# A change to a kernel

A Trainium2 kernel in Tile. Each change is traced through the code before it is run; then its result is given, and at the end why.

## The inputs

From the reference program:

~~~python
kernel_name = 'mk_adaln_attn_ffn_d2_seqx_r8_0fa919'
~~~

The reference program's inputs, by name, type and shape:

~~~text
x: float32 [16, 128, 128]
cond_8: float32 [16, 8]
L0_cond_skill_gate: float32 [8, 128, 512]
L0_cond_skill_up: float32 [8, 128, 512]
L0_cond_skill_down: float32 [8, 512, 128]
L0_cond_shared_gate: float32 [128, 512]
L0_cond_shared_up: float32 [128, 512]
L0_cond_shared_down: float32 [512, 128]
L0_attn_key_in: float32 [256, 4, 128]
L0_attn_value_in: float32 [256, 4, 128]
L0_attn_ln_g: float32 [128]
L0_attn_ln_b: float32 [128]
L0_attn_Wu: float32 [256, 128]
L0_attn_bu: float32 [256]
L0_attn_Wv: float32 [256, 128]
L0_attn_bv: float32 [256]
L0_attn_Wb: float32 [128, 128]
L0_attn_bb: float32 [128]
L0_attn_qqw: float32 [128]
L0_attn_qqb: float32 [128]
L0_attn_qkw: float32 [128]
L0_attn_qkb: float32 [128]
L0_attn_lqw: float32 [128]
L0_attn_lqb: float32 [128]
L0_attn_lkw: float32 [128]
L0_attn_lkb: float32 [128]
L0_attn_Wo: float32 [128, 256]
L0_attn_bo: float32 [128]
L0_attn_w_rel: float32 [127]
L0_cond2_W_base: float32 [128, 128]
L0_cond2_b_base: float32 [128]
L0_cond2_As: float32 [8, 16, 128]
L0_cond2_Bs: float32 [8, 128, 16]
L0_ffn_w_gate: float32 [384, 128]
L0_ffn_w_up: float32 [384, 128]
L0_ffn_w_down: float32 [128, 384]
L1_cond_weight: float32 [8, 128, 128]
L1_cond_mask: float32 [128, 128]
L1_cond_bias: float32 [128]
L1_attn_weight_q: float32 [128, 128]
L1_attn_weight_k: float32 [128, 128]
L1_attn_weight_v: float32 [128, 128]
L1_attn_theta: float32 [128]
L1_cond2_W_up: float32 [8, 256, 128]
L1_cond2_b_up: float32 [8, 256]
L1_cond2_W_gate: float32 [8, 256, 128]
L1_cond2_b_gate: float32 [8, 256]
L1_cond2_W_down: float32 [8, 128, 256]
L1_cond2_b_down: float32 [8, 128]
L1_ffn_sim_matrix: float32 [128, 16]
L1_ffn_gates: float32 [16]
L1_ffn_q_proj: float32 [16, 128, 128]
L1_ffn_k_proj: float32 [16, 128, 128]
L1_ffn_v_proj: float32 [16, 128, 128]
L1_ffn_o_proj: float32 [16, 128, 128]
~~~

## The kernel

This version passes the check below. Parts that the changes do not touch are left out, as marked.

~~~python
import math
from contextlib import ExitStack
import numpy as np
import concourse.bass as bass
import concourse.tile as tile
from concourse import mybir
from concourse.bass import ds
from concourse.masks import make_identity
from concourse._compat import with_exitstack
F32 = mybir.dt.float32
F32R = mybir.dt.float32r
I32 = mybir.dt.int32
I16 = mybir.dt.int16
U16 = mybir.dt.uint16
U32 = mybir.dt.uint32
AF = mybir.ActivationFunctionType
ALU = mybir.AluOpType
AX = mybir.AxisListType
P = 128
NB = 16
NT = 2048
NBLK = 4
BIG = 1.0e30
def bc(ap, shape):
    return ap.broadcast_to(shape)
def f32(ap):
    return ap.bitcast(F32)
@with_exitstack
def tile_kernel(ctx: ExitStack, tc: tile.TileContext, a: dict, out: bass.AP):
    WB = 12
# ... lines 31 to 37 stand in the diff
    const = ctx.enter_context(pool("const"))
    psp = ctx.enter_context(tc.tile_pool(name="psp", bufs=5, space=bass.MemoryType.PSUM))
    n_ps = [0]
    def ps(tag="mm", bufs=4):
        n_ps[0] += 1
        return psp.tile([P, 512], F32, tag=tag, name=f"{tag}_{n_ps[0]}", bufs=bufs)
    def acc():
        return ps("acc", 3)
    def aux():
        return ps("aux", 1)
    def mm(o, lhsT, rhs, start=True, stop=True):
        nc.tensor.matmul(o, lhsT=lhsT, rhs=rhs, start=start, stop=stop)
    def mm3(o, W, X, start=True, stop=True):
        mm(o, W[0], X[0], start, False)
        mm(o, W[0], X[1], False, False)
        mm(o, W[1], X[0], False, stop)
    def copy(eng, dst, src):
        if eng is nc.scalar:
            nc.scalar.copy(dst, src)
        elif eng is nc.gpsimd:
            nc.gpsimd.tensor_scalar(dst, src, 1.0, 1.0, ALU.mult, ALU.mult)
        else:
            nc.vector.tensor_copy(dst, src)
    def split(hi, lo, src, eng_hi, eng_lo):
        copy(eng_hi, hi, src)
        eng_lo.tensor_tensor(lo, src, f32(hi), ALU.subtract)
    V, S, G = nc.vector, nc.scalar, nc.gpsimd
    def blks(i):
        return slice(i * 512, i * 512 + 512)
    def toks(b):
        return slice(b * P, b * P + P)
    xT = const.tile([P, NT], F32, name="xT")
    ck = const.tile([P, 160], F32, name="ck")
    cb = ck[:, 0:128].rearrange("p (b e) -> p b e", b=NB)
    kc = ck[:, 128:144]
    acols = const.tile([P, 17], F32, name="acols")
    ident = const.tile([P, P], F32, name="ident")
    ones = const.tile([P, P], F32, name="ones")
    sel = const.tile([1, 2, NB], I32, name="sel")
    wsel = const.tile([P, 2, NB], F32, name="wsel")
    (LNG, LNB, BU0, BU1, BB, BO, QW, QB, QWS, QBS, KW, KB, KWS, KBS, CB2, L1B, THETA) = range(17)
    def col(i):
        return acols[:, i:i + 1]
    pL = ctx.enter_context(pool("pL", "right"))
    wbt = pL.tile([P, NB, P], F32, name="wbt")
    a1 = pL.tile([P, 3, P], F32, name="a1")
    dmat = pL.tile([P, P], F32, name="dmat")
    Mh = pL.tile([P, P], F32R, name="Mh")
    Ml = pL.tile([P, P], F32R, name="Ml")
    sim = pL.tile([P, 16], F32, name="sim")
    gb = pL.tile([P, 16], F32, name="gb")
    half = pL.tile([P, 16], F32, name="half")
    pC_cm = pool("pC")
    pC = pC_cm.__enter__()
    fwh = {n: pC.tile([P, 3, P], F32R if n != "down" else F32, name=f"fh_{n}") for n in ("up", "gate", "down")}
    fwl = {n: pC.tile([P, 3, P], F32R, name=f"fl_{n}") for n in ("up", "gate")}
    wb = pC.tile([P, NB, P], F32, name="wb")
    pB_cm = pool("pB")
    pB = pB_cm.__enter__()
    atok = pB.tile([P, NB, P], F32, name="atok")
    awh = pB.tile([P, 640], F32R, name="awh")
    awl = pB.tile([P, 640], F32R, name="awl")
    awo = pB.tile([P, 256], F32, name="awo")
    xnh = pB.tile([P, NT], F32R, name="xnh")
    xnl = pB.tile([P, NT], F32R, name="xnl")
    rq = pB.tile([P, 16, P], F32, tag="big", name="rq", bufs=2)
    rk = pB.tile([P, 16, P], F32, tag="big", name="rk", bufs=2)
    bm = pB.tile([P, P], F32, name="bm")
    bvb = pB.tile([P, 256], F32, name="bvb")
    tabs = [pB.tile([P, 16], F32, name=f"tC{i}") for i in range(2)]
    st = pB.tile([P, NB, 6], F32, name="st")
    mv = pB.tile([P, NB, 2], F32, name="mv")
    var = pB.tile([P, NB], F32, name="var")
    rstd = pB.tile([P, NB], F32, name="rstd")
    mhalf = pB.tile([P, NB], F32, name="mhalf")
    pA_cm = pool("pA")
    pA = pA_cm.__enter__()
# ... lines 115 to 117 left out
    nc.sync.dma_start(out=ck, in_=a["condk"].partition_broadcast(P))
    nc.scalar.dma_start(out=xT[:, blks(0)], in_=a["xT"][:, blks(0)])
    raws = []
    for k in range(4):
        raw = pA.tile([P, 2, P], F32, tag="raw", name=f"raw{k}", bufs=4)
        nc.sync.dma_start(out=raw.rearrange("p g i -> p (g i)"), in_=a["sw"][:, k * 256:(k + 1) * 256])
        raws.append(raw)
    nc.sync.dma_start(out=sw, in_=a["sw"][:, 1024:1536])
    nc.gpsimd.dma_start(out=acols, in_=a["acols"])
    nc.gpsimd.dma_start(out=gb, in_=a["gates"].partition_broadcast(P))
    make_identity(nc, ident)
    rt = pA
    B8 = [P, NB, 8]
    k8 = kc[:, 0:8].unsqueeze(1).broadcast_to(B8)
    k8m = ck[:, 144:152].unsqueeze(1).broadcast_to(B8)
    def first_argmax(v, nm):
        m = rt.tile([P, NB, 1], F32, name=f"m_{nm}")
        V.tensor_reduce(m, v, AX.X, ALU.max)
        eq = rt.tile(B8, F32, name=f"eq_{nm}")
        V.tensor_tensor(eq, v, m.broadcast_to(B8), ALU.is_equal)
        t = rt.tile(B8, F32, name=f"t_{nm}")
        V.scalar_tensor_tensor(t, eq, -100.0, k8, ALU.mult, ALU.add)
        ix = rt.tile([P, NB, 1], F32, name=f"ix_{nm}")
        V.tensor_reduce(ix, t, AX.X, ALU.min)
        return m, ix
    m1, i1 = first_argmax(cb, "r1")
    V.tensor_scalar(sel[0:1, 0, :], i1[0:1, :, 0], 100.0, None, ALU.add)
    oh = rt.tile(B8, F32, name="oh")
    V.tensor_tensor(oh, k8m, i1.broadcast_to(B8), ALU.is_equal)
    cb2 = rt.tile(B8, F32, name="cb2")
    V.scalar_tensor_tensor(cb2, oh, -BIG, cb, ALU.mult, ALU.add)
    m2, i2 = first_argmax(cb2, "r2")
    V.tensor_scalar(sel[0:1, 1, :], i2[0:1, :, 0], 100.0, None, ALU.add)
    def split_raw(k):
        S.copy(swh[:, k, :, :], raws[k])
        V.tensor_tensor(swl[:, k, :, :], raws[k], f32(swh[:, k, :, :]), ALU.subtract)
    def split_x(blk):
        xh = pA.tile([P, 512], F32R, tag="xh", name=f"xh{blk}", bufs=2)
        xl = pA.tile([P, 512], F32R, tag="xl", name=f"xl{blk}", bufs=2)
        split(xh, xl, xT[:, blks(blk)], V, V)
        return xh, xl
    x0 = split_x(0)
    for k in range(4):
        split_raw(k)
    def shared(blk, X):
        hs = []
        for k in range(4):
            pg = ps()
            pu = ps()
            mm3(pg, (swh[:, k, 0, :], swl[:, k, 0, :]), X)
            mm3(pu, (swh[:, k, 1, :], swl[:, k, 1, :]), X)
            g = pA.tile([P, 512], F32, tag="g", name=f"g{blk}_{k}", bufs=3)
            S.activation(g, pg, AF.Gelu_apprx_tanh)
            h = pA.tile([P, 512], F32, tag="hs", name=f"hs{blk}_{k}", bufs=8)
            V.tensor_tensor(h, pu, g, ALU.mult)
            hs.append(h)
        return hs
    rw = rt.tile(B8, F32, name="rw")
    V.tensor_tensor(rw, cb, m1.broadcast_to(B8), ALU.subtract)
    S.activation(rw, rw, AF.Exp)
    th = rt.tile([P, 1], F32, name="th")
    S.activation(th, col(THETA), AF.Exp, scale=0.0)
    S.activation(gb, gb, AF.Exp, scale=-1.0)
    V.tensor_scalar(gb, gb, 1.0, None, ALU.add)
    V.reciprocal(gb, gb)
    rsum = rt.tile([P, NB, 1], F32, name="rsum")
    V.tensor_reduce(rsum, rw, AX.X, ALU.add)
    V.reciprocal(rsum, rsum)
    V.tensor_tensor(rw, rw, rsum.broadcast_to(B8), ALU.mult)
    w1 = rt.tile([P, NB, 1], F32, name="w1")
    V.tensor_reduce(w1, rw, AX.X, ALU.max)
    rw2 = rt.tile(B8, F32, name="rw2")
    V.scalar_tensor_tensor(rw2, oh, -2.0, rw, ALU.mult, ALU.add)
    w2 = rt.tile([P, NB, 1], F32, name="w2")
    V.tensor_reduce(w2, rw2, AX.X, ALU.max)
    den = rt.tile([P, NB, 1], F32, name="den")
    V.tensor_tensor(den, w1, w2, ALU.add)
    V.reciprocal(den, den)
    SC = 1.0 / 12.0
    for s, w in enumerate((w1, w2)):
        V.tensor_tensor(w, w, den, ALU.mult)
        part = rt.tile([P, NB, 1], F32, name=f"part{s}")
        V.tensor_scalar(part, w, 1.0 - SC, None, ALU.mult)
# ... lines 201 to 320 stand in the diff
            mm(pg[:, k * P:(k + 1) * P], w[:, k * P:(k + 1) * P], xT[:, toks(b)])
        for k in range(4):
# ... lines 323 to 356 stand in the diff
        dst_l = gview(xnl)[:, :, bs, :]
        (V.tensor_copy if n == 1 else S.copy)(dst_h, src)
# ... lines 359 to 382 stand in the diff
    pwl = pW.tile([P, 48, P], F32R, name="pwl")
    def load_pw(i, src0, hi, lo, p, eng):
        t = p.tile([P, 4, P], F32, tag="pst", name=f"pst{src0}_{i}", bufs=2)
        c0 = src0 + i * 512
# ... lines 387 to 402 stand in the diff
            for h in range(2):
                gs = toks(g2 * 2 + h)
                mm3(pv[:, h * 256:(h + 1) * 256], (xnh[:, gs], xnl[:, gs]), (awh[:, 384:640], awl[:, 384:640]))
            v = pb2.tile([P, 2, 256], F32, tag="v", name=f"v{g2}", bufs=8)
# ... lines 407 to 412 stand in the diff
                for ll in range(4):
                    l = l4 * 4 + ll
                    mm(pr[:, toks(ll)], R[:, l, :], gview(base)[:, :, l, :])
                ls = slice(l4 * 4, l4 * 4 + 4)
# ... lines 417 to 422 stand in the diff
            for gg in range(4):
                gs = toks(blk * 4 + gg)
                mm(psc[:, toks(gg)], kT[:, gs], qT[:, gs])
            t = pb2.tile([P, 4, P], F32, tag="t", name=f"t{blk}")
# ... lines 427 to 451 stand in the diff
    ru = pD.tile([P, 3, NT], F32, name="ru")
    amax = pD.tile([P, 4], F32, name="amax")
    xqh = pD.tile([P, NT], F32R, tag="xqh", name="xqh")
    xql = pD.tile([P, NT], F32R, tag="xql", name="xql")
    rg = pD.tile([P, 3, NT], F32, name="rg")
    yT = rg[:, 0, :]
    QM = 1.0 / 32767.0
    iq = pD.tile([P, P], F32, name="iq")
    G.tensor_scalar(iq, ident, QM, 1.0, ALU.mult, ALU.mult)
    def allmax(m, nm, between=None):
        r = pD.tile([P, 1], F32, name=f"r_{nm}")
        V.tensor_reduce(r, m, AX.X, ALU.max)
        pr = aux()
        mm(pr[:, 0:P], r.broadcast_to([P, P]), iq)
        if between:
            between()
        t = pD.tile([P, 1], F32, name=f"t1_{nm}")
        V.tensor_reduce(t, pr[:, 0:P], AX.X, ALU.max)
        return t
    idle = pD.tile([P, P], F32, name="idle")
    G.memset(idle, 0.0)
    def keep_clock(n, v=None):
        pi = ps()
        for i in range(n):
            if v is None:
                mm(pi[:, 0:P], idle, idle)
            else:
                mm(pi, idle, v)
    def qscale(t, f, nm):
        k = pD.tile([P, 1], F32, name=f"k_{nm}")
        s = pD.tile([P, 1], F32, name=f"s_{nm}")
        V.reciprocal(k, t)
# ... lines 484 to 486 left out
        else:
            f12 = pD.tile([P, 1], F32, name=f"f12_{nm}")
# ... lines 489 to 492 left out
    gq = pD.tile([P, 3, NT], I16, name="gq")
    uq = pD.tile([P, 3, NT], I16, name="uq")
# ... lines 495 to 498 left out
    tiles = [(k, blk) for k in range(3) for blk in range(NBLK)]
    wide = [(k, slice(h * 1024, h * 1024 + 1024)) for h in range(2) for k in range(3)]
    def absmax(o, v):
        V.tensor_reduce(o, v, AX.X, ALU.max, apply_absolute_value=True)
    with tc.manual_schedule(engines=MANUAL):
        for blk in range(NBLK):
            py = ps()
            for bb in range(4):
                b = blk * 4 + bb
                mm(py[:, bb * P:(bb + 1) * P], wb[:, b, :], xT[:, toks(b)])
            S.activation(yT[:, blks(blk)], py, AF.Identity, bias=col(CB2))
            absmax(amax[:, blk:blk + 1], yT[:, blks(blk)])
# ... lines 511 to 513 left out
        S.activation(warm, ones[:, 0:1], AF.Sigmoid)
        xqs = []
        def quant_x(blk):
            xqs.append(pD.tile([P, 512], I16, tag="ia", name=f"xq{blk}", bufs=3))
            V.tensor_scalar(xqs[blk], yT[:, blks(blk)], r1, None, ALU.mult)
            S.copy(xqh[:, blks(blk)], xqs[blk])
        def quant_x_low(blk):
            V.tensor_tensor(xql[:, blks(blk)], xqs[blk], f32(xqh[:, blks(blk)]), ALU.subtract)
        raw = [None] * 24
        def first_mm(n):
            k, blk = tiles[n % 12]
            nm = "gate" if n < 12 else "up"
            raw[n] = ps() if n % 7 < 4 else acc()
            mm3(raw[n], (fwh[nm][:, k, :], fwl[nm][:, k, :]), (xqh[:, blks(blk)], xql[:, blks(blk)]))
        def first_copy(n):
            k, blk = tiles[n % 12]
            S.copy((rg if n < 12 else ru)[:, k, blks(blk)], raw[n])
# ... lines 531 to 548 left out
        for n in range(4, 16):
# ... lines 550 to 552 left out
            else:
                tg = allmax(mcol[:, 0, :], "gate", between=lambda: (first_max(12), first_copy(12)))
                sg, kg = qscale(tg, s1, "gate")
# ... lines 556 to 558 left out
        def do_gq(i):
            k, sl = wide[i]
            G.tensor_scalar(gq[:, k, sl], rg[:, k, sl], kg, 1.0, ALU.mult, ALU.mult)
# ... lines 562 to 565 left out
        def do_sgq(i):
            sgq = pD.tile([P, 1024], U16, tag="ib", name=f"sgq{i}", bufs=4)
            G.tensor_scalar(sgq, sgts[i], 65536.0, 1.0, ALU.mult, ALU.mult)
# ... lines 569 to 591 left out
        su, ku = qscale(allmax(mcol[:, 1, :], "up", between=lambda: do_p(0)), s1, "up")
# ... lines 593 to 600 left out
        au01 = pD.tile([P, 2, NT], I16, tag="xqh", name="au01")
        au2 = pD.tile([P, 2, NT], I16, tag="xql", name="au2")
        au = [au01[:, 0, :], au01[:, 1, :], au2[:, 0, :]]
        for i in range(6):
            k, sl = wide[i]
            S.activation(au[k][:, sl], ru[:, k, sl], AF.Abs, scale=ku)
            G.tensor_scalar(uq[:, k, sl], ru[:, k, sl], ku, 1.0, ALU.mult, ALU.mult)
        s2, kp = qscale(allmax(mcol[:, 2, 0:6], "p"), sgf, "p")
        V.tensor_tensor(sgu, s2, su, ALU.mult)
        parts = [(k, slice(h * 512, h * 512 + 512)) for k in range(2) for h in range(2)] + wide[2:]
        for i, (k, sl) in enumerate(parts):
            w = sl.stop - sl.start
            ag = pD.tile([P, 1024], I16, tag="ib", name=f"ag{i}", bufs=4)
            S.activation(ag[:, 0:w], rg[:, k, sl], AF.Abs, scale=kp)
            G.tensor_scalar(gq[:, k, sl], rg[:, k, sl], kp, 1.0, ALU.mult, ALU.mult)
# ... lines 616 to 621 left out
    def last(blk, po):
        sl = blks(blk)
        for k in range(3):
            oq = pD.tile([P, 512], I16, tag="ia", name=f"oq{blk}_{k}", bufs=3)
            V.scalar_tensor_tensor(oq, gq[:, k, sl], ko, uq[:, k, sl], ALU.mult, ALU.mult)
            of = pD.tile([P, 512], F32, tag="of", name=f"of{blk}_{k}", bufs=3)
            S.copy(of, oq)
            mm(po, fwh["down"][:, k, :], of, k == 0, k == 2)
        V.scalar_tensor_tensor(xT[:, sl], po, so, xT[:, sl], ALU.mult, ALU.add)
    for blk in range(NBLK):
# ... lines 632 to 648 left out
    def e1(blk):
        sl = blks(blk)
        pcx = ps()
        for bb in range(4):
# ... lines 653 to 656 left out
        S.activation(cT, pcx, AF.Identity, bias=col(L1B))
# ... lines 658 to 662 left out
        for bb in range(4):
# ... lines 664 to 673 left out
        for bb in range(4):
# ... lines 675 to 679 left out
        po = ps()
        for bb in range(4):
# ... lines 682 to 684 left out
        for bb in range(4):
# ... lines 686 to 692 left out
            for k in range(2):
                s_ = pE.tile([P, P], F32, tag="s2", name=f"s2_{b}_{k}", bufs=2)
# ... lines 695 to 704 left out
    def route(blk):
# ... lines 706 to 709 left out
        for bb in range(4):
# ... lines 711 to 713 left out
        def rtile(shape, nm, dt=F32):
            return pE.tile(shape, dt, tag="r_" + nm, name=f"r_{nm}{blk}", bufs=1)
        nrm = rtile([P, 4], "nrm")
# ... lines 717 to 725 left out
        for bb in range(4):
# ... lines 727 to 754 left out
        for bb in range(4):
# ... lines 756 to 760 left out
    def qkv(blk, between):
        sl = blks(blk)
        pq, pk, pv = acc(), acc(), acc()
# ... lines 764 to 778 left out
        S.activation(q, pq, AF.Copy, scale=RS)
        V.tensor_copy(k, pk)
        S.copy(vT, pv)
        return q, k, vT
    def attend(blk, q, k, vT, n, ps_, share):
        psc = ps_()
        pvt = ps_()
        for bb in range(4):
            mm(psc[:, toks(bb)], q[:, toks(bb)], k[:, toks(bb)])
        for bb in range(4):
            nc.tensor.transpose(pvt[:, toks(bb)], vT[:, toks(bb)], ident)
        v = pE.tile([P, 512], F32, tag="cm", bufs=2, name=f"vv{blk}")
        nm = pE.tile([P, 4], F32, tag="nm", name=f"nm{blk}")
# ... lines 792 to 797 left out
        pieces = [range(b0, b0 + n) for b0 in range(0, 4, n)]
        pets, pos = [], []
        for pc in pieces:
            bs = slice(pc[0], pc[0] + n)
            V.tensor_reduce(nm[:, bs], psc[:, pc[0] * P:(pc[0] + n) * P].rearrange("p (b s) -> p b s", b=n),
                            AX.X, ALU.max, negate=True)
            for bb in pc:
                S.activation(es[:, bb, :], psc[:, toks(bb)], AF.Exp, bias=nm[:, bb:bb + 1],
                             accum_out=sm[:, bb:bb + 1])
            if pc[0] == 0:
                S.copy(v, pvt)
            V.reciprocal(sm[:, bs], sm[:, bs])
            V.tensor_tensor(wn[:, bs, :], wr_[blk][:, bs, :], sm[:, bs].unsqueeze(2).broadcast_to([P, n, 16]), ALU.mult)
            pet = ps_()
            for bb in pc:
                nc.tensor.transpose(pet[:, toks(bb)], es[:, bb, :], ident)
            sl = slice(pc[0] * P, (pc[0] + n) * P)
            S.copy(eT[:, sl], pet[:, sl])
            poT = ps_()
            for bb in pc:
                mm(poT[:, toks(bb)], v[:, toks(bb)], eT[:, toks(bb)])
            S.copy(oh_[:, sl], poT[:, sl])
            V.tensor_tensor(ol_[:, sl], poT[:, sl], f32(oh_[:, sl]), ALU.subtract)
        px = ps_()
        for bb in range(4):
            nc.tensor.transpose(px[:, toks(bb)], xT[:, toks(blk * 4 + bb)], ident)
        ac = pE.tile([P, 4, P], F32, tag="ac", name=f"ac{blk}", bufs=2)
        S.copy(ac, px.rearrange("p (b c) -> p b c", b=4))
        ac2 = pE.tile([P, 4, P], F32, tag="ac2", name=f"ac2{blk}") if share else None
        def group(bb, e4):
            def f():
                py = ps()
                es_ = slice(e4 * 4, e4 * 4 + 4)
                mm3(py, (oh_[:, toks(bb)], ol_[:, toks(bb)]),
                    (poh[:, es_, :].rearrange("p e c -> p (e c)"), pol[:, es_, :].rearrange("p e c -> p (e c)")))
                wcol = lambda e: wn[:, bb, e4 * 4 + e:e4 * 4 + e + 1]
                for e in range(4):
                    if share and e == 3 and e4 < 3:
                        t = ac2[:, bb, :]
                        if e4 > 0:
                            t = pE.tile([P, P], F32, tag="act", name=f"act{blk}_{bb}_{e4}", bufs=3)
                        S.activation(t, py[:, toks(e)], AF.Copy, scale=wcol(e))
                        if e4 > 0:
                            G.tensor_tensor(ac2[:, bb, :], ac2[:, bb, :], t, ALU.add)
                    else:
                        V.scalar_tensor_tensor(ac[:, bb, :], py[:, toks(e)], wcol(e), ac[:, bb, :], ALU.mult, ALU.add)
                if share and e4 == 3:
                    V.tensor_tensor(ac[:, bb, :], ac[:, bb, :], ac2[:, bb, :], ALU.add)
                if e4 == 3:
                    nc.sync.dma_start(out=out[toks(blk * 4 + bb), :], in_=ac[:, bb, :])
# ... lines 848 to 859 left out
    for i in range(4):
        load_pw(i, 48 * P, poh, pol, pE, G)
# ... lines 862 to 866 left out
    for blk in range(NBLK):
        last = blk == NBLK - 1
# ... lines 869 to 871 left out
        todo = attend(blk, *qkv_, 2 if last else 4, acc if last else ps, last)
# ... lines 873 to 876 left out
def layouts(i):
    T = lambda m: np.ascontiguousarray(np.asarray(m).T)
    g = {k: np.asarray(v) for k, v in i.items()}
    o = {}
    o["xT"] = T(g["x"].reshape(NT, P))
# ... lines 882 to 884 left out
    def pack(gate, up, down):
        return np.concatenate([gate, up, down.reshape(4, P, P).transpose(1, 0, 2).reshape(P, 512)], axis=1)
    o["ew"] = np.stack([pack(g["L0_cond_skill_gate"][e], g["L0_cond_skill_up"][e], g["L0_cond_skill_down"][e]) for e in range(8)])
# ... lines 888 to 891 left out
    wo = T(g[p + "Wo"])
    o["aw"] = np.concatenate([T(g[p + "Wb"]), T(g[p + "Wu"]), T(g[p + "Wv"]), wo[:P], wo[P:]], axis=1)
    bu = g[p + "bu"]
    bb = g[p + "bb"]
# ... lines 896 to 901 left out
    o["bv"] = g[p + "bv"].reshape(1, 256)
    l = np.arange(P) // 8
    j = np.arange(P) % 8
    o["wrel"] = g[p + "w_rel"][63 + l[:, None] - l[None, :]]
    keep = (j[:, None] == j[None, :]) & (l[:, None] <= l[None, :])
    o["negm"] = np.where(keep, np.float32(0.0), np.float32(-BIG))
    half = 64
    inv = np.float32(10000.0) ** (-np.arange(half, dtype=np.float32) / np.float32(half))
    sinus = (np.arange(16, dtype=np.float32)[None, :] * inv[:, None]).astype(np.float32)
    s, c = np.sin(sinus), np.cos(sinus)
    o["rope"] = np.concatenate([np.concatenate([c, c]), np.concatenate([-s, s])], axis=1).astype(np.float32)
    p = "L0_cond2_"
    o["c2w"] = np.concatenate([T(g[p + "W_base"]), g[p + "As"].reshape(P, P), g[p + "Bs"].transpose(0, 2, 1).reshape(P, P)], axis=1)
# ... lines 915 to 920 left out
    o["ropem"] = rm.reshape(P, 16 * P)
    o["conder"] = np.repeat(T(c8), 16, axis=0)
    for n in ("up", "gate"):
        o["fw_" + n] = g["L0_ffn_w_" + n].reshape(3, P, P).transpose(1, 0, 2).reshape(P, 384)
    o["fw_down"] = g["L0_ffn_w_down"]
    w = g["L1_cond_weight"].reshape(8, 8, 16, P)
    o["l1w"] = w.transpose(0, 2, 1, 3).reshape(P, 8 * P)
    m = g["L1_cond_mask"].reshape(8, 16, P).transpose(1, 0, 2)
    o["l1m"] = np.broadcast_to(m[None], (8, 16, 8, P)).reshape(P, 8 * P)
    o["condgo"] = np.repeat(T(c8), 16, axis=0)
    o["delta"] = np.tile(np.eye(16, dtype=np.float32), (8, 1))
    p = "L1_attn_"
    o["a1w"] = np.concatenate([T(g[p + "weight_q"]), T(g[p + "weight_k"]), g[p + "weight_v"]], axis=1)
    n = np.arange(P)
    diff = n[None, :] - n[:, None]
    o["dT"] = np.where(diff >= 0, np.float32(0.96875) ** np.maximum(diff, 0).astype(np.float32), np.float32(0.0)).astype(np.float32)
    p = "L1_cond2_"
    wd = g[p + "W_down"].transpose(0, 2, 1).reshape(8, 2, P, P).transpose(0, 2, 1, 3).reshape(8, P, 256)
    bcol = lambda b, k: b.reshape(8, k, P).transpose(0, 2, 1)
    o["e2w"] = np.concatenate([g[p + "W_up"].transpose(0, 2, 1), g[p + "W_gate"].transpose(0, 2, 1), wd,
                               bcol(g[p + "b_up"], 2), bcol(g[p + "b_gate"], 2), bcol(g[p + "b_down"], 1)], axis=2)
    p = "L1_ffn_"
    o["sim"] = g[p + "sim_matrix"]
    o["gates"] = g[p + "gates"].reshape(1, 16)
    o["pw"] = np.concatenate([g[p + f"{n}_proj"].transpose(1, 0, 2).reshape(P, 16 * P) for n in "qkvo"], axis=1)
    return {k: np.ascontiguousarray(v) for k, v in o.items()}
def kernel(**inputs):
    import concourse.bacc as _bacc
    from concourse.bass_utils import run_bass_kernel_spmd as _run
    nc = _bacc.Bacc("TRN2", target_bir_lowering=False, num_devices=1)
    arrays = layouts(inputs)
    aps = {k: nc.dram_tensor(k, v.shape, mybir.dt.from_np(v.dtype), kind="ExternalInput").ap() for k, v in arrays.items()}
    out = nc.dram_tensor("out", (NT, P), F32, kind="ExternalOutput").ap()
    with tile.TileContext(nc, schedule_with_timeline_sim=True) as tc:
# ... lines 955 to 957 stand in the diff
~~~

## The check

Each version is built for the chip and then run in the instruction-level simulator with its race detector on. The run must end, and the outputs must be finite and agree with the reference within bounds. A version can fail by a data race, a semaphore race, a deadlock, NaN or inf, wrong values, a read of memory that it has not written, or a refusal by the build. The simulator fills memory that was never written with NaN and refuses most reads of bytes that still belong to an earlier tile. Tile gives a tile its slot at its first write; tiles of one tag take their slots in the order in which the code first writes them, while other ready work may be reordered; a deadlock over slots is found when the kernel is built.

## Change 1, to the kernel above

~~~diff
--- before.py
+++ after.py
@@ -31,7 +31,7 @@
     E2 = 8
     HOLD = 6
     ET = mybir.EngineType
-    MANUAL = {ET.PE, ET.DVE, ET.Activation, ET.Pool}
+    MANUAL = {ET.PE, ET.DVE, ET.Activation, ET.Pool, ET.SP}
     nc = tc.nc
     def pool(name, side=None):
         return tc.tile_pool(name=name, bufs=1, reuse_waits="tile", side=side)
@@ -201,120 +201,152 @@
         V.scalar_tensor_tensor(wsel[:, s, :].unsqueeze(2), w, SC, part, ALU.mult, ALU.add)
     def gview(t):
         return t.rearrange("c (g l j) -> c g l j", g=16, l=16, j=8)
-    def prep_b(stage):
-        if stage == 0:
-            G.memset(ones, 1.0)
-            G.memset(mhalf, -0.5)
-            nc.gpsimd.dma_start(out=rq.rearrange("p l m -> p (l m)"), in_=a["ropem"])
-            nc.gpsimd.dma_start(out=bvb, in_=a["bv"].partition_broadcast(P))
-            nc.gpsimd.dma_start(out=bm, in_=a["wrel"])
-            ngm = pA.tile([P, P], F32, name="ngm")
-            nc.gpsimd.dma_start(out=ngm, in_=a["negm"])
-            G.tensor_tensor(bm, bm, ngm, ALU.add)
-            rc = pA.tile([P, 32], F32, name="rc")
-            nc.gpsimd.dma_start(out=rc, in_=a["rope"])
-            for tC, b_, bs in ((tabs[0], QB, QBS), (tabs[1], KB, KBS)):
-                V.tensor_scalar(tC, rc[:, 0:16], col(b_), None, ALU.mult)
-                V.scalar_tensor_tensor(tC, rc[:, 16:32], col(bs), tC, ALU.mult, ALU.add)
-        elif stage == 1:
-            V.tensor_scalar(rk, rq, col(KW), None, ALU.mult)
-            V.tensor_scalar(rq, rq, col(QW), None, ALU.mult)
-        else:
-            nc.gpsimd.dma_start(out=awo, in_=a["aw"][:, 640:896])
-            for h in range(2):
-                hs_ = slice(h * 320, h * 320 + 320)
-                t = pA.tile([P, 320], F32, tag="awst", name=f"awst{h}", bufs=2)
-                nc.gpsimd.dma_start(out=t, in_=a["aw"][:, hs_])
-                split(awh[:, hs_], awl[:, hs_], t, V, G)
-    def prep_c():
-        c2 = pA.tile([P, 3, P], F32, name="c2")
-        nc.gpsimd.dma_start(out=c2.rearrange("p k o -> p (k o)"), in_=a["c2w"])
-        cer = pA.tile([P, NB], F32, name="cer")
-        nc.gpsimd.dma_start(out=cer, in_=a["conder"])
+    def loads_b():
+        nc.sync.dma_start(out=rq.rearrange("p l m -> p (l m)"), in_=a["ropem"])
+    def small_loads():
+        nc.sync.dma_start(out=bvb, in_=a["bv"].partition_broadcast(P))
+        nc.sync.dma_start(out=bm, in_=a["wrel"])
+        nc.sync.dma_start(out=ngm, in_=a["negm"])
+        nc.sync.dma_start(out=rc, in_=a["rope"])
+        nc.sync.dma_start(out=cer, in_=a["conder"])
+        nc.sync.dma_start(out=cgo, in_=a["condgo"])
+        nc.sync.dma_start(out=dl, in_=a["delta"])
+        nc.sync.dma_start(out=sim, in_=a["sim"])
+    ngm = pA.tile([P, P], F32, name="ngm")
+    rc = pA.tile([P, 32], F32, name="rc")
+    cer = pA.tile([P, NB], F32, name="cer")
+    cgo = pA.tile([P, NB], F32, name="cgo")
+    dl = pA.tile([P, 16], F32, name="dl")
+    def tables():
+        G.tensor_tensor(bm, bm, ngm, ALU.add)
+        for tC, b_, bs in ((tabs[0], QB, QBS), (tabs[1], KB, KBS)):
+            V.tensor_scalar(tC, rc[:, 0:16], col(b_), None, ALU.mult)
+            V.scalar_tensor_tensor(tC, rc[:, 16:32], col(bs), tC, ALU.mult, ALU.add)
+    def rope_k():
+        V.tensor_scalar(rk, rq, col(KW), None, ALU.mult)
+    def rope_q():
+        V.tensor_scalar(rq, rq, col(QW), None, ALU.mult)
+    awst = {}
+    def load_aw(h):
+        awst[h] = pA.tile([P, 320], F32, tag="awst", name=f"awst{h}", bufs=2)
+        nc.sync.dma_start(out=awst[h], in_=a["aw"][:, h * 320:h * 320 + 320])
+        if h == 1:
+            nc.sync.dma_start(out=awo, in_=a["aw"][:, 640:896])
+    def split_aw(h):
+        hs_ = slice(h * 320, h * 320 + 320)
+        split(awh[:, hs_], awl[:, hs_], awst[h], V, G)
+    c2 = pA.tile([P, 3, P], F32, name="c2")
+    ash = pA.tile([P, P], F32R, name="ash")
+    asl = pA.tile([P, P], F32R, name="asl")
+    bsp = {}
+    def load_c2():
+        nc.sync.dma_start(out=c2.rearrange("p k o -> p (k o)"), in_=a["c2w"])
+    def split_c2():
         V.tensor_scalar(cer, cer, 2.0, None, ALU.mult)
-        ash = pA.tile([P, P], F32R, name="ash")
-        asl = pA.tile([P, P], F32R, name="asl")
-        split(ash, asl, c2[:, 1, :], S, G)
-        for q4 in range(4):
-            b4 = slice(q4 * 4, q4 * 4 + 4)
-            bs = pA.tile([P, 4, P], F32, tag="bs", name=f"bs{q4}")
-            G.tensor_tensor(bs, c2[:, 2, :].unsqueeze(1).broadcast_to([P, 4, P]),
-                            cer[:, b4].unsqueeze(2).broadcast_to([P, 4, P]), ALU.mult)
-            bsh = pA.tile([P, 4, P], F32R, tag="bsh", name=f"bsh{q4}")
-            bsl = pA.tile([P, 4, P], F32R, tag="bsl", name=f"bsl{q4}")
-            split(bsh, bsl, bs, S, G)
-            pw_ = aux()
-            mm3(pw_, (ash, asl), (bsh.rearrange("p b o -> p (b o)"), bsl.rearrange("p b o -> p (b o)")))
-            V.tensor_tensor(wb[:, b4, :], pw_.rearrange("p (b o) -> p b o", b=4),
-                            c2[:, 0, :].unsqueeze(1).broadcast_to([P, 4, P]), ALU.add)
-        for nm in ("gate", "up", "down"):
-            nat = pA.tile([P, 3, 4, 32], F32, tag="nat", name=f"nat_{nm}", bufs=3)
-            nc.gpsimd.dma_start(out=nat.rearrange("p k n f -> p (k n f)"), in_=a["fw_" + nm])
-            nv = nat.rearrange("p k n f -> p (k n) f")
-            s = pA.tile([P, 12, 1], F32, tag="s", name=f"s_{nm}")
-            V.tensor_reduce(s, nv, AX.X, ALU.max, apply_absolute_value=True)
-            V.tensor_scalar(s, s, 1.0 / 7.0, 1e-12, ALU.mult, ALU.max)
-            ri = pA.tile([P, 12, 1], F32, tag="ri", name=f"ri_{nm}")
-            V.reciprocal(ri, s)
-            V.tensor_tensor(nv, nv, ri.broadcast_to([P, 12, 32]), ALU.mult)
-            nq = pA.tile([P, 12, 32], I16, tag="nq", name=f"nq_{nm}")
-            V.tensor_copy(nq, nv)
-            V.tensor_scalar(nq, nq, 7.0, -8.0, ALU.min, ALU.max)
-            V.tensor_tensor(nv, nq, s.broadcast_to([P, 12, 32]), ALU.mult)
-            pt = aux()
-            for k in range(3):
-                nc.tensor.transpose(pt[:, k * P:(k + 1) * P], nat[:, k, :, :].rearrange("p n f -> p (n f)"), ident)
-            ptv = pt[:, 0:384].rearrange("p (k o) -> p k o", k=3)
-            S.copy(fwh[nm], ptv)
-            if nm != "down":
-                V.tensor_tensor(fwl[nm], ptv, f32(fwh[nm]), ALU.subtract)
-    def prep_e():
-        cgo = pA.tile([P, NB], F32, name="cgo")
-        nc.gpsimd.dma_start(out=cgo, in_=a["condgo"])
-        dl = pA.tile([P, 16], F32, name="dl")
-        nc.gpsimd.dma_start(out=dl, in_=a["delta"])
-        cdh = pA.tile([P, 256], F32R, name="cdh")
-        cdl = pA.tile([P, 256], F32R, name="cdl")
+        split(ash, asl, c2[:, 1, :], V, G)
+    def low_rank_pre(q4):
+        b4 = slice(q4 * 4, q4 * 4 + 4)
+        bs = pA.tile([P, 4, P], F32, tag="bs", name=f"bs{q4}")
+        G.tensor_tensor(bs, c2[:, 2, :].unsqueeze(1).broadcast_to([P, 4, P]),
+                        cer[:, b4].unsqueeze(2).broadcast_to([P, 4, P]), ALU.mult)
+        bsh = pA.tile([P, 4, P], F32R, tag="bsh", name=f"bsh{q4}")
+        bsl = pA.tile([P, 4, P], F32R, tag="bsl", name=f"bsl{q4}")
+        split(bsh, bsl, bs, V, G)
+        bsp[q4] = (bsh.rearrange("p b o -> p (b o)"), bsl.rearrange("p b o -> p (b o)"))
+    def low_rank(q4):
+        pw_ = aux()
+        mm3(pw_, (ash, asl), bsp[q4])
+        V.tensor_tensor(wb[:, q4 * 4:q4 * 4 + 4, :], pw_.rearrange("p (b o) -> p b o", b=4),
+                        c2[:, 0, :].unsqueeze(1).broadcast_to([P, 4, P]), ALU.add)
+    nats = {}
+    def load_nat(nm):
+        nats[nm] = pA.tile([P, 3, 4, 32], F32, tag="nat", name=f"nat_{nm}", bufs=2)
+        nc.sync.dma_start(out=nats[nm].rearrange("p k n f -> p (k n f)"), in_=a["fw_" + nm])
+    def quant_1(nm):
+        nv = nats[nm].rearrange("p k n f -> p (k n) f")
+        s = pA.tile([P, 12, 1], F32, tag="s", name=f"s_{nm}")
+        V.tensor_reduce(s, nv, AX.X, ALU.max, apply_absolute_value=True)
+        V.tensor_scalar(s, s, 1.0 / 7.0, 1e-12, ALU.mult, ALU.max)
+        ri = pA.tile([P, 12, 1], F32, tag="ri", name=f"ri_{nm}")
+        V.reciprocal(ri, s)
+        V.tensor_tensor(nv, nv, ri.broadcast_to([P, 12, 32]), ALU.mult)
+        nats[nm, "s"] = s
+    def quant_2(nm):
+        nv = nats[nm].rearrange("p k n f -> p (k n) f")
+        nq = pA.tile([P, 12, 32], I16, tag="nq", name=f"nq_{nm}")
+        V.tensor_copy(nq, nv)
+        V.tensor_scalar(nq, nq, 7.0, -8.0, ALU.min, ALU.max)
+        V.tensor_tensor(nv, nq, nats[nm, "s"].broadcast_to([P, 12, 32]), ALU.mult)
+    def quant_3(nm):
+        pt = aux()
+        for k in range(3):
+            nc.tensor.transpose(pt[:, k * P:(k + 1) * P], nats[nm][:, k, :, :].rearrange("p n f -> p (n f)"), ident)
+        ptv = pt[:, 0:384].rearrange("p (k o) -> p k o", k=3)
+        S.copy(fwh[nm], ptv)
+        if nm != "down":
+            V.tensor_tensor(fwl[nm], ptv, f32(fwh[nm]), ALU.subtract)
+    cdh = pA.tile([P, 256], F32R, name="cdh")
+    cdl = pA.tile([P, 256], F32R, name="cdl")
+    lwm, lhl = {}, {}
+    def weights_cd():
         cd = pA.tile([P, NB, 16], F32, name="cd")
         G.tensor_tensor(cd, cgo.unsqueeze(2).broadcast_to([P, NB, 16]),
                         dl.unsqueeze(1).broadcast_to([P, NB, 16]), ALU.mult)
-        split(cdh, cdl, cd.rearrange("p b o -> p (b o)"), S, G)
-        for k in range(8):
-            lw = pA.tile([P, P], F32, tag="lw", name=f"lw{k}", bufs=2)
-            lm = pA.tile([P, P], F32, tag="lm", name=f"lm{k}", bufs=1)
-            nc.gpsimd.dma_start(out=lw, in_=a["l1w"][:, k * P:(k + 1) * P])
-            nc.gpsimd.dma_start(out=lm, in_=a["l1m"][:, k * P:(k + 1) * P])
-            G.tensor_tensor(lw, lw, lm, ALU.mult)
-            lh = pA.tile([P, P], F32R, tag="lh", name=f"lh{k}", bufs=2)
-            ll = pA.tile([P, P], F32R, tag="ll", name=f"ll{k}", bufs=1)
-            split(lh, ll, lw, S, G)
-            pw_ = aux()
-            mm3(pw_[:, 0:256], (lh, ll), (cdh, cdl))
-            S.copy(wbt[:, :, k * 16:(k + 1) * 16], pw_[:, 0:256].rearrange("p (b o) -> p b o", b=NB))
-        nc.gpsimd.dma_start(out=a1.rearrange("p k o -> p (k o)"), in_=a["a1w"])
-        nc.gpsimd.dma_start(out=dmat, in_=a["dT"])
+        split(cdh, cdl, cd.rearrange("p b o -> p (b o)"), V, G)
+    def load_l1(q):
+        lw = pA.tile([P, 256], F32, tag="lw", name=f"lw{q}", bufs=2)
+        lm = pA.tile([P, 256], F32, tag="lm", name=f"lm{q}", bufs=1)
+        nc.sync.dma_start(out=lw, in_=a["l1w"][:, q * 256:(q + 1) * 256])
+        nc.sync.dma_start(out=lm, in_=a["l1m"][:, q * 256:(q + 1) * 256])
+        lwm[q] = (lw, lm)
+    def mask_l1(q):
+        lw, lm = lwm[q]
+        G.tensor_tensor(lw, lw, lm, ALU.mult)
+        lh = pA.tile([P, 256], F32R, tag="lh", name=f"lh{q}", bufs=2)
+        ll = pA.tile([P, 256], F32R, tag="ll", name=f"ll{q}", bufs=2)
+        split(lh, ll, lw, V, G)
+        lhl[q] = (lh, ll)
+    def mix_l1(q):
+        lh, ll = lhl[q]
+        pw_ = aux()
+        for h in range(2):
+            hs_ = slice(h * P, h * P + P)
+            mm3(pw_[:, h * 256:(h + 1) * 256], (lh[:, hs_], ll[:, hs_]), (cdh, cdl))
+        for h in range(2):
+            k = q * 2 + h
+            S.copy(wbt[:, :, k * 16:(k + 1) * 16], pw_[:, h * 256:(h + 1) * 256].rearrange("p (b o) -> p b o", b=NB))
+    def load_a1():
+        nc.sync.dma_start(out=a1.rearrange("p k o -> p (k o)"), in_=a["a1w"])
+        nc.sync.dma_start(out=dmat, in_=a["dT"])
+    def scale_a1():
         V.tensor_scalar(a1[:, 0, :], a1[:, 0, :], th, None, ALU.mult)
         V.tensor_scalar(a1[:, 1, :], a1[:, 1, :], th, None, ALU.mult)
+    def product_a1():
         pM = aux()
         mm(pM[:, 0:P], a1[:, 0, :], a1[:, 1, :])
-        S.copy(Mh, pM[:, 0:P])
+        V.tensor_copy(Mh, pM[:, 0:P])
         V.tensor_tensor(Ml, pM[:, 0:P], f32(Mh), ALU.subtract)
-        nc.gpsimd.dma_start(out=sim, in_=a["sim"])
-        ssq = pA.tile([P, 16], F32, name="ssq")
+    ssq = pA.tile([P, 16], F32, name="ssq")
+    snrm = pA.tile([P, 16], F32, name="snrm")
+    def sim_1():
         V.tensor_tensor(ssq, sim, sim, ALU.mult)
         pn = aux()
         mm(pn[:, 0:16], ones, ssq)
-        G.memset(half, 0.5)
-        snrm = pA.tile([P, 16], F32, name="snrm")
         V.tensor_copy(snrm, pn[:, 0:16])
         G.tensor_tensor(snrm, snrm, half, ALU.pow)
+    def sim_2():
         V.tensor_scalar(snrm, snrm, 1e-12, None, ALU.max)
         V.reciprocal(snrm, snrm)
         V.tensor_tensor(sim, sim, snrm, ALU.mult)
+    ew = {}
+    hjob = {}
+    def load_ew(b):
+        for s in range(2):
+            ew[b, s] = pA.tile([P, 1536], F32, tag="ew", name=f"ew{b}_{s}", bufs=6)
+            r = nc.sync.value_load(sel[0:1, s, b:b + 1], min_val=0, max_val=7)
+            nc.sync.dma_start(out=ew[b, s], in_=a["ew"][ds(r, 1), :, :].rearrange("a p f -> p (a f)"))
     def job(b, s):
-        w = pA.tile([P, 1536], F32, tag="ew", name=f"ew{b}_{s}", bufs=6)
-        r = nc.sync.value_load(sel[0:1, s, b:b + 1], min_val=0, max_val=7)
-        nc.sync.dma_start(out=w, in_=a["ew"][ds(r, 1), :, :].rearrange("a p f -> p (a f)"))
+        w = ew[b, s]
         pg = ps()
         pu = ps()
         for k in range(4):
@@ -323,34 +355,47 @@
             mm(pu[:, k * P:(k + 1) * P], w[:, 512 + k * P:640 + k * P], xT[:, toks(b)])
         g = pA.tile([P, 512], F32, tag="g", name=f"eg{b}_{s}", bufs=3)
         S.activation(g, pg, AF.Gelu_apprx_tanh)
-        h = pA.tile([P, 512], F32, tag="h", name=f"h{b}_{s}", bufs=3)
+        h = pA.tile([P, 512], F32, tag="h", name=f"h{b}_{s}", bufs=4)
         V.scalar_tensor_tensor(h, g, wsel[:, s, b:b + 1], pu, ALU.mult, ALU.mult)
-        return w, h
-    def down(b, hs, jobs):
+        hjob[b, s] = h
+    hsh = {}
+    def down(b):
         pd = acc()
+        hs = hsh[b // 4]
         bb = b % 4
         for k in range(4):
             mm(pd[:, 0:P], hs[k][:, bb * P:(bb + 1) * P], sw[:, k * P:(k + 1) * P], k == 0, False)
-        for s, (w, h) in enumerate(jobs):
+        for s in range(2):
+            w, h = ew[b, s], hjob[b, s]
             for k in range(4):
                 mm(pd[:, 0:P], h[:, k * P:(k + 1) * P], w[:, 1024 + k * P:1152 + k * P], False, s == 1 and k == 3)
         S.copy(atok[:, b, :], pd[:, 0:P])
-        V.bn_stats(st[:, b, :], atok[:, b, :])
+        V.bn_stats(st[:, b, :], pd[:, 0:P])
         V.bn_aggr(mv[:, b, :], st[:, b, :])
-    def norm(b0, n):
+    nrm = {}
+    def norm_1(b0, n):
+        bs = slice(b0, b0 + n)
+        G.tensor_scalar(var[:, bs], mv[:, bs, 1], 1.0, 1e-5, ALU.mult, ALU.add)
+        G.tensor_tensor(rstd[:, bs], var[:, bs], mhalf[:, bs], ALU.pow)
+    def norm_2(b0, n):
+        pt = acc()
+        pr = aux()
+        xns = []
+        for i in range(n):
+            b = b0 + i
+            xn = pA.tile([P, P], F32, tag="xn", name=f"xn{b}", bufs=4)
+            V.tensor_scalar(xn, atok[:, b, :], mv[:, b, 0:1], rstd[:, b:b + 1], ALU.subtract, ALU.mult)
+            xns.append(xn)
+        for i in range(n):
+            nc.tensor.transpose(pr[:, toks(i)], atok[:, b0 + i, :], ident)
+        for i in range(n):
+            nc.tensor.transpose(pt[:, toks(i)], xns[i], ident)
+        nrm[b0] = (pt, pr)
+    def norm_3(b0, n):
         bs = slice(b0, b0 + n)
         w = n * P
-        G.tensor_scalar(var[:, bs], mv[:, bs, 1], 1.0, 1e-5, ALU.mult, ALU.add)
-        G.tensor_tensor(rstd[:, bs], var[:, bs], mhalf[:, bs], ALU.pow)
-        pt = ps()
-        pr = aux()
-        for i in range(n):
-            b = b0 + i
-            xn = pA.tile([P, P], F32, tag="xn", name=f"xn{b}", bufs=2)
-            V.tensor_scalar(xn, atok[:, b, :], mv[:, b, 0:1], rstd[:, b:b + 1], ALU.subtract, ALU.mult)
-            nc.tensor.transpose(pt[:, toks(i)], xn, ident)
-            nc.tensor.transpose(pr[:, toks(i)], atok[:, b, :], ident)
-        xg = pA.tile([P, 512], F32, tag="xg", name=f"xg{b0}", bufs=2)
+        pt, pr = nrm[b0]
+        xg = pA.tile([P, 512], F32, tag="xg", name=f"xg{b0}", bufs=1)
         S.activation(xg[:, 0:w], pt[:, 0:w], AF.Identity, bias=col(LNB), scale=col(LNG))
         src = xg[:, 0:w].rearrange("c (l g j) -> c g l j", l=n, g=16, j=8)
         dst_h = gview(xnh)[:, :, bs, :]
@@ -359,24 +404,96 @@
         V.tensor_tensor(dst_l, src, f32(dst_h), ALU.subtract)
         xs = slice(b0 * P, b0 * P + w)
         V.scalar_tensor_tensor(xT[:, xs], pr[:, 0:w], col(BO), xT[:, xs], ALU.add, ALU.add)
-    for i in range(1, 4):
-        nc.sync.dma_start(out=xT[:, blks(i)], in_=a["xT"][:, blks(i)])
-    for blk in range(NBLK):
-        hs = shared(blk, x0 if blk == 0 else split_x(blk))
-        if blk < 3:
-            prep_b(blk)
-        if blk == 2:
-            prep_c()
-        if blk == 3:
-            prep_e()
-        for bb in range(4):
-            b = blk * 4 + bb
-            jobs = [job(b, s) for s in range(2)]
-            down(b, hs, jobs)
-            if blk == 3:
-                norm(b, 1)
-        if blk < 3:
-            norm(blk * 4, 4)
+    def load_x(blk):
+        nc.sync.dma_start(out=xT[:, blks(blk)], in_=a["xT"][:, blks(blk)])
+    xsp = {0: x0}
+    def sx(blk):
+        xsp[blk] = split_x(blk)
+    plan = {b: ([], [], []) for b in range(NB)}
+    def at(b, part, f, *args):
+        plan[b][part].append(lambda: f(*args))
+    at(0, 0, small_loads)
+    at(0, 0, load_x, 1)
+    at(2, 0, load_x, 2)
+    at(2, 0, loads_b)
+    at(4, 0, load_x, 3)
+    at(4, 0, load_aw, 0)
+    at(4, 0, load_aw, 1)
+    at(6, 0, load_c2)
+    at(6, 0, load_nat, "gate")
+    at(7, 0, load_nat, "up")
+    at(8, 0, load_l1, 0)
+    at(9, 0, load_l1, 1)
+    at(9, 0, load_nat, "down")
+    at(10, 0, load_a1)
+    at(11, 0, load_l1, 2)
+    at(12, 0, load_l1, 3)
+    for b in range(NB - 3):
+        at(b, 0, load_ew, b + 3)
+    at(1, 1, tables)
+    at(2, 1, sx, 1)
+    at(3, 1, rope_k)
+    at(4, 1, rope_q)
+    at(6, 1, split_aw, 0)
+    at(7, 1, split_aw, 1)
+    at(7, 1, sx, 2)
+    at(8, 1, split_c2)
+    at(8, 1, low_rank_pre, 0)
+    at(8, 2, weights_cd)
+    at(11, 1, sx, 3)
+    for q4 in range(4):
+        if q4:
+            at(8 + q4, 1, low_rank_pre, q4)
+        at(9 + q4, 2, low_rank, q4)
+    for i, nm in enumerate(("gate", "up", "down")):
+        at(8 + 2 * i, 1, quant_1, nm)
+        at(9 + 2 * i, 1, quant_2, nm)
+        at(10 + 2 * i, 2, quant_3, nm)
+    for q in range(4):
+        at(10 + q, 1, mask_l1, q)
+        if q < 2:
+            at(11 + q, 2, mix_l1, q)
+    at(12, 1, scale_a1)
+    at(13, 2, product_a1)
+    at(14, 1, sim_1)
+    at(15, 1, sim_2)
+    for blk in range(3):
+        at(4 * blk + 5, 1, norm_1, 4 * blk, 4)
+        at(4 * blk + 5, 2, norm_2, 4 * blk, 4)
+        at(4 * blk + 6, 1, norm_3, 4 * blk, 4)
+    for b in (12, 13):
+        at(b + 2, 1, norm_1, b, 1)
+        at(b + 2, 2, norm_2, b, 1)
+    with tc.manual_schedule(engines=MANUAL):
+        G.memset(ones, 1.0)
+        G.memset(mhalf, -0.5)
+        G.memset(half, 0.5)
+        for b in range(3):
+            load_ew(b)
+        for b in range(NB):
+            if b % 4 == 0:
+                hsh[b // 4] = shared(b // 4, xsp[b // 4])
+            for f in plan[b][0]:
+                f()
+            job(b, 0)
+            for f in plan[b][1]:
+                f()
+            if b:
+                down(b - 1)
+            job(b, 1)
+            for f in plan[b][2]:
+                f()
+        norm_3(12, 1)
+        down(15)
+        norm_1(14, 1)
+        norm_3(13, 1)
+        norm_2(14, 1)
+        norm_1(15, 1)
+        mix_l1(2)
+        norm_3(14, 1)
+        norm_2(15, 1)
+        mix_l1(3)
+        norm_3(15, 1)
     pA_cm.__exit__(None, None, None)
     pW = ctx.enter_context(pool("pW", "right"))
     pwh = pW.tile([P, 48, P], F32R, name="pwh")
@@ -387,16 +504,16 @@
         nc.sync.dma_start(out=t.rearrange("p k h -> p (k h)"), in_=a["pw"][:, c0:c0 + 512])
         sl = slice(4 * i, 4 * i + 4)
         split(hi[:, sl, :], lo[:, sl, :], t, eng, G)
-    with pool("pb2") as pb2:
+    with pool("pb2") as pb2, tc.manual_schedule(engines=MANUAL):
         base = pb2.tile([P, NT], F32, name="base")
         qT = pb2.tile([P, NT], F32, name="qT")
         kT = pb2.tile([P, NT], F32, name="kT")
-        def proj(c0, dst, bi):
-            for blk in range(NBLK):
-                pj = ps()
-                mm3(pj, (awh[:, c0:c0 + P], awl[:, c0:c0 + P]), (xnh[:, blks(blk)], xnl[:, blks(blk)]))
-                S.activation(dst[:, blks(blk)], pj, AF.Silu, bias=col(bi))
-        proj(0, base, BB)
+        def proj(c0, dst, bi, blk):
+            pj = ps()
+            mm3(pj, (awh[:, c0:c0 + P], awl[:, c0:c0 + P]), (xnh[:, blks(blk)], xnl[:, blks(blk)]))
+            S.activation(dst[:, blks(blk)], pj, AF.Silu, bias=col(bi))
+        for blk in range(NBLK):
+            proj(0, base, BB, blk)
         vt = []
         for g2 in range(8):
             pv = ps()
@@ -407,6 +524,8 @@
             V.tensor_tensor(v, pv.rearrange("p (h e) -> p h e", h=2), bvb.unsqueeze(1).broadcast_to([P, 2, 256]), ALU.add)
             S.activation(v, v, AF.Silu)
             vt += [v[:, 0, :], v[:, 1, :]]
+        for i in range(6):
+            load_pw(i, 0, pwh, pwl, pb2, G)
         for l4 in range(4):
             for dst, R, tC in ((qT, rq, tabs[0]), (kT, rk, tabs[1])):
                 pr = ps()
@@ -417,6 +536,11 @@
                 V.tensor_tensor(gview(dst)[:, :, ls, :].rearrange("c g l j -> c l g j"),
                                 pr.rearrange("c (l g j) -> c l g j", l=4, g=16),
                                 tC[:, ls].unsqueeze(2).unsqueeze(3).broadcast_to([P, 4, 16, 8]), ALU.add)
+        u = [pB.tile([P, NT], F32, tag="big", name=f"u{i}", bufs=2) for i in range(2)]
+        for blk in range(NBLK):
+            proj(P, u[0], BU0, blk)
+        for i in range(6, 12):
+            load_pw(i, 0, pwh, pwl, pb2, G)
         kks = []
         for blk in range(NBLK):
             psc = ps()
@@ -427,25 +551,32 @@
             V.scalar_tensor_tensor(
                 t, psc.rearrange("p (g n) -> p g n", g=4), 1.0 / 64.0,
                 bm.unsqueeze(1).broadcast_to([P, 4, P]), ALU.mult, ALU.add)
-            kk = pb2.tile([P, 4, P], F32, tag="kk", name=f"kk{blk}", bufs=3)
+            kk = pb2.tile([P, 4, P], F32, tag="kk", name=f"kk{blk}", bufs=4)
             V.scalar_tensor_tensor(kk, t, 0.0, t, ALU.max, ALU.mult)
             kks.append(kk)
-        u = [pB.tile([P, NT], F32, tag="big", name=f"u{i}", bufs=2) for i in range(2)]
-        proj(P, u[0], BU0)
-        proj(2 * P, u[1], BU1)
-        for i in range(12):
-            load_pw(i, 0, pwh, pwl, pb2, G)
         for blk in range(NBLK):
-            po = acc()
-            for ec in range(2):
-                pq = ps()
-                for gg in range(4):
-                    mm(pq[:, toks(gg)], vt[blk * 4 + gg][:, ec * P:(ec + 1) * P], kks[blk][:, gg, :])
-                y = pb2.tile([P, 512], F32, tag="y", name=f"y{blk}_{ec}", bufs=3)
-                V.tensor_tensor(y, pq, u[ec][:, blks(blk)], ALU.mult)
-                mm(po, awo[:, toks(ec)], y, ec == 0, ec == 1)
-            xv = xT.rearrange("c (l g j) -> c g l j", l=16, g=16, j=8)[:, blk * 4:blk * 4 + 4, :, :]
-            V.tensor_tensor(xv, po.rearrange("c (g l j) -> c g l j", g=4, l=16, j=8), xv, ALU.add)
+            proj(2 * P, u[1], BU1, blk)
+        pos, ys = {}, {}
+        def quad(i):
+            blk, ec = i // 2, i % 2
+            pq = ps()
+            for gg in range(4):
+                mm(pq[:, toks(gg)], vt[blk * 4 + gg][:, ec * P:(ec + 1) * P], kks[blk][:, gg, :])
+            ys[i] = pb2.tile([P, 512], F32, tag="y", name=f"y{blk}_{ec}", bufs=3)
+            V.tensor_tensor(ys[i], pq, u[ec][:, blks(blk)], ALU.mult)
+        def wo(i):
+            blk, ec = i // 2, i % 2
+            if ec == 0:
+                pos[blk] = acc()
+            mm(pos[blk], awo[:, toks(ec)], ys[i], ec == 0, ec == 1)
+            if ec:
+                xv = xT.rearrange("c (l g j) -> c g l j", l=16, g=16, j=8)[:, blk * 4:blk * 4 + 4, :, :]
+                V.tensor_tensor(xv, pos[blk].rearrange("c (g l j) -> c g l j", g=4, l=16, j=8), xv, ALU.add)
+        quad(0)
+        for i in range(1, 8):
+            quad(i)
+            wo(i - 1)
+        wo(7)
     pB_cm.__exit__(None, None, None)
     pD_cm = pool("pD")
     pD = pD_cm.__enter__()
@@ -955,3 +1086,4 @@
         tile_kernel(tc, aps, out)
     r = _run(nc, [arrays], core_ids=[0])
     return r.results[0]["out"].reshape(NB, P, P)
+TCKW=dict(schedule_with_timeline_sim=True)
~~~

### Trace

1. The hunks in order.
   - MANUAL gains `ET.SP`.
   - `prep_b/prep_c/prep_e` become small functions (loads on SP, splits on V and G, PE products through `aux()`). Tags are `awst` 2, `nat` 2, `bs`/`bsh`/`bsl` with no `bufs`, `lw` 2, `lm` 1, `lh`/`ll` 2. `ew` loads move to `load_ew`, 6 slots.
   - `job`/`down` split up: `h` goes to 4 slots and `bn_stats` now reads PSUM `pd`.
   - `norm` becomes `norm_1/2/3`: `pt` from `acc()`, `pr` from `aux()`, `xn` 4 slots, `xg` 1.
   - A `plan` table with parts 0, 1, 2 per batch runs under `tc.manual_schedule(engines=MANUAL)`.
   - The attention section goes under a manual schedule too: `kk` 4 slots, `proj` per block, `quad`/`wo` pipelined.
   - `TCKW` is appended at module level.

2. Iteration order for batch b: `shared` when b%4==0, `plan[b][0]`, `job(b,0)`, `plan[b][1]`, `down(b-1)`, `job(b,1)`, `plan[b][2]`. Within one list the order is that of the `at(...)` calls. PE, DVE, Activation, Pool and SP are in the manual set, so each is taken to issue in this written order.

3. Question: does SP jam on `ew`? `load_ew(0..2)` fill 6 slots. `load_ew(3)` at b=0 takes the slots of `ew[0,*]`, last read in `down(0)` at b=1. So SP at b stands until `down(b)` at b+1, and a load placed in part 0 of b' runs only after `down(b'-1)`, which comes after part 1 of b'. Consumers that sit later than (b',1) are therefore written behind that `down(b'-1)`.
   - `loads_b` at 2, `rope_k` at (3,1).
   - `load_aw` at 4, `split_aw` at (6,1).
   - `load_c2` at 6, `split_c2` at (8,1).
   - `nat` gate at 6, `quant_1` at (8,1).
   - `load_l1(3)` at 12, `mask_l1(3)` at (13,1).

   The `load_ew` entries are appended after the other part-0 entries, so those loads precede that batch's `ew`. All consumers are late enough.

4. Question: do `lm` (1 slot) and `nat` (2 slots) jam SP? `lm1`, issued at 9, waits for `mask_l1(0)` at (10,1), whose data was loaded at 8. `nat_down` at 9 waits for `quant_3("gate")` at (10,2). Behind both stands `load_ew(12)`, first needed at b=12. Batches 10 and 11 use `ew` issued at 7 and 8. On SP alone this drains.

5. `lh`/`ll`, 2 slots: `mask_l1(2)` at (12,1) needs `mix_l1(0)` at (11,2), and `mask_l1(3)` at (13,1) needs `mix_l1(1)` at (12,2). Both readers come earlier in the code.

6. The tags `bs`, `bsh`, `bsl` carry no `bufs`, and `pool` gives `bufs=1`, so each has one slot. The placements are `at(8, 1, low_rank_pre, 0)`, then `at(8 + q4, 1, low_rank_pre, q4)` and `at(9 + q4, 2, low_rank, q4)`. So pre(0) is at (8,1), pre(1) at (9,1), low_rank(0) at (9,2), pre(2) at (10,1), low_rank(1) at (10,2). Every pre(q), q≥1, is written before the reader of the previous `bsh`. DVE must stop at the `bsh` copy of pre(q) until PE has run low_rank(q-1).

7. Does that close at b=9? DVE stands at the copy into `bsh1`. PE must pass `down(8)` and `job(9,1)`, then `low_rank(0)`. `down(8)` needs `h` of batch 8, written by DVE at b=8. `job(9,1)` takes the two `mm` banks of `job(8,1)`, released by DVE at b=8. `low_rank(0)` takes the single `aux` bank, last held by `pr` of `norm_2(0,4)` and released by `norm_3(0,4)` at (6,1). Operands `bsp[0]` and `ash/asl` come from (8,1). Nothing in that list waits for DVE work behind the blocked copy. PE reads `bsh0`, DVE goes on. The wait at b=9 resolves.

8. Now b=10, with `aux` followed by first write. In `plan[9][2]` come `low_rank(0)`, then `norm_2(4,4)` (blk=1: 4·1+5=9). The first bank is released by `V.tensor_tensor(wb[...])`; then `norm_2` does `pr = aux()` and transposes four `atok` blocks into it. That `pr` is read only by `V.scalar_tensor_tensor(xT[:, xs], pr[:, 0:w], ...)` in `norm_3(4,4)`, placed at `at(4 * blk + 6, 1, norm_3, ...)` = (10,1). `aux` has `ps("aux", 1)`: one bank, held until that DVE instruction.

9. Order in `plan[10][1]`: `low_rank_pre(2)` (first loop), `quant_1("up")`, `mask_l1(0)`, then `norm_3(4,4)` (last loop). So DVE meets `copy(V, bsh2, bs2)` before `norm_3(4,4)`.
   - DVE: the copy into `bsh2` waits until `bsh1` is free, meaning `mm3(pw_, (ash, asl), bsp[1])` of `low_rank(1)` has run.
   - PE: `low_rank(1)` at (10,2) must write `pw_ = aux()`, which waits for the bank of `pr`, meaning `norm_3(4,4)` on DVE.
   - DVE: `norm_3(4,4)` stands behind the `bsh2` copy.

   That is a cycle of two engines and two one-slot tags.

10. Question: can anything break it? A second `aux` bank: no, `bufs` is 1, and 4 `mm` + 3 `acc` + 1 `aux` fill the 8 banks the Trainium skill gives for PSUM. Moving the copy to another engine: `split(bsh, bsl, bs, V, G)` names V. DVE running ahead: the Trainium skill gives its queue as strict FIFO, and the manual schedule fixes the build order. Another order of first writes: `pr` of (9,2) precedes `pw_` of (10,2) in the code, so `low_rank(1)` cannot take the bank first.

11. Remaining places. `G.tensor_tensor` on `bs`, `cer`, `ash` touches SBUF only. `bn_stats` from `pd` is a VectorE read of PSUM. `kk` at 4 slots holds all four blocks until `quad` reads them. `u` takes the `big` slots after the last reads of `rq`/`rk` in the `l4` loop. In `quad`/`wo`, `y` has 3 slots with at most two alive. `TCKW` is not read in the printed lines.

12. Weighing: the wait cycle at b=10 needs no particular timing. It follows from written order plus one-slot tags, and it is met while the build allocates slots, before any value exists. Nothing earlier was found. The forecast is that the build finds instructions waiting on each other for ever: DVE on `bsh`, PE on `aux`.

Verdict before the run: it deadlocks (chance of passing: 5 in 100).

### Result

The version deadlocked.

~~~text
DeadlockException: Deadlock detected!
Tile lm1_1089 (needed by I-1091, InstDMACopy from kernel.py::300) is waiting for a slot of tag 'lm' of pool 'pA' (bufs=1); all of that tag's slots are held by lm0_1000.
Tile bsh2_1235 (needed by I-1237, InstTensorCopy from kernel.py::60) is waiting for a slot of tag 'bsh' of pool 'pA' (bufs=1); all of that tag's slots are held by bsh1_1132.
Tile aux_84_1285 (needed by I-1286, InstMatmult from kernel.py::49) is waiting for a slot of tag 'aux' of pool 'psp' (bufs=1); all of that tag's slots are held by aux_78_1178.
If the tiles on a line above must be live at the same time, raise bufs= for their tag or give some of them another tag.
  line 1085, in kernel: with tile.TileContext(nc, schedule_with_timeline_sim=True) as tc:
~~~

## Trying a fix

Step 9 found it: bsh2_1235 waits on bsh1_1132, and aux_84_1285 (`low_rank(1)`) on aux_78_1178, the `pr` of `norm_2(4,4)`. Pool stalls too, so lm0_1000 blocks lm1_1089. `sim_1` and both late `mix_l1` calls meet a held `pr` likewise; `pr` needs an `acc` bank.

~~~diff
--- before.py
+++ after.py
@@ -380,5 +380,5 @@
     def norm_2(b0, n):
         pt = acc()
-        pr = aux()
+        pr = acc()
         xns = []
         for i in range(n):
~~~

`low_rank(1)` then waits only for the `wb` add at b=9, so PE frees `bsh1` and DVE reaches `norm_3(4,4)`. `sim_1` and `mix_l1(2)`, `mix_l1(3)` no longer need a bank held by `pr`. The risk is three `acc` banks for `pt`, `pr` and `pd`: at the tail, `pt` of `norm_2(13,1)` waits for `norm_3(12,1)`, which nothing behind it blocks. PSUM stays at 8 banks. Left-out lines and the SBUF total of `pA` remain uncertain. Chance of passing: 82 in 100.

The patched version passed the check.

The pass confirms that `pr` in an `acc` bank ends the deadlock. It does not test the `sim_1` and `mix_l1` conflicts alone, and the patched version was not run on a chip. The forecast's "waits only for the `wb` add" holds for the bank: `low_rank(1)` also needs `bsp[1]`. The patch cures the fault and leaves the written order as it is, but `pr` now waits for an `acc` bank instead of the `aux` bank, and one `acc` bank is left for `down` while `pt` and `pr` are held.

## Why change 1 failed

Under `tc.manual_schedule(engines=MANUAL)` each engine keeps its written order, as the message fits, and the check's text gives first writes of one tag in code order. So a one-slot tag's last reader may not stand, on its engine, behind work that waits for the next writer of that slot. Before the change, `prep_c` wrote each `mm3` directly after its `split`, outside these manual blocks, and the single `bsh` and `aux` slots did no harm.

On a chip. The build stops while the instructions are being ordered, so no program exists and nothing reaches a chip.

The trace in hindsight. The forecast was right. Step 9 decided it, on the one-slot counts of steps 6 and 8. One detail of step 7 is false: of the two `mm` banks of `job(8,1)`, DVE releases only that of `pu`, while that of `pg` is released by `S.activation(g, pg, ...)`; the step's conclusion stands. The result settles the question of step 10: nothing broke the cycle. Step 4 rightly treated `lm` as draining on SP alone; the trace did not mention that Pool is held behind the blocked copy. It also passed over `sim_1` at (14,1), written before `norm_3(8,4)`, and `mix_l1(2)` and `mix_l1(3)` in the tail, each written before the release of `pr`; the first deadlock hid these. Step 3 was borne out as far as b=9; its later loads, step 5 and the attention part of step 11 were not reached by the failing run, and the patched version shows no fault there. No step of the verdict rested on left-out lines.

To carry over. When work is split into stages placed in a manual order, list for each tag who must release the slot that its next tile takes; tags of one slot are the tightest. An engine may reach the next writer before the release and wait there, as DVE does at b=9. Check that the release does not itself stand behind that wait, directly or through the other engines and their slots.
